# A change to a kernel

A Trainium2 kernel in Tile for eight cores. Each change is traced through the code before it is run; then its result is given, and at the end why.

## The inputs

From the reference program:

~~~python
kernel_name = 'mk_seq_postln_d2_jaxref_r8_0e98e3'
~~~

The reference program's inputs, by name, type and shape, before any split over the cores:

~~~text
L0_attn_x: bfloat16 [8, 256, 256]
L0_attn_w_qkv: bfloat16 [256, 768]
L0_attn_w_out: bfloat16 [256, 256]
L0_attn_ln_scale: bfloat16 [16]
L0_attn_ln_bias: bfloat16 [16]
L0_ffn_w_gate: bfloat16 [1024, 256]
L0_ffn_w_up: bfloat16 [1024, 256]
L0_ffn_w_down: bfloat16 [256, 1024]
L1_attn_wq: bfloat16 [256, 256]
L1_attn_wk: bfloat16 [256, 256]
L1_attn_wv: bfloat16 [256, 256]
L1_attn_wo: bfloat16 [256, 256]
L1_attn_rel_pos: bfloat16 [127, 8]
L1_ffn_router_w: bfloat16 [8, 256]
L1_ffn_w_gate: bfloat16 [8, 256, 176]
L1_ffn_w_up: bfloat16 [8, 256, 176]
L1_ffn_w_down: bfloat16 [8, 176, 256]
L1_ffn_sw_gate: bfloat16 [256, 704]
L1_ffn_sw_up: bfloat16 [256, 704]
L1_ffn_sw_down: bfloat16 [704, 256]
L1_ffn_shared_gate_w: bfloat16 [256]
~~~

## The kernel

This version passes the check below.

~~~python
from contextlib import ExitStack
import ml_dtypes
import numpy as np
import concourse.bass as bass
from concourse import mybir
from concourse.kernels.custom_comms.mesh import tile_mesh_allgather_device
_CORES = ("core_a", "core_b", "hbm")
BF = mybir.dt.bfloat16
F32 = mybir.dt.float32
ACT = mybir.ActivationFunctionType
ALU = mybir.AluOpType
AX = mybir.AxisListType
EPS = 1e-5
LIFT = 70.0
PHASE1 = """
p P 3 p P T p P 2 p P 6 p P a p P a A 3 a a a A A a A a A a A f D A A A f A T T f A A F f F f f q F q q F F F R Q 3 Q 2 Q
"""
PHASE2 = """
a a a a a a a a A a A a A a A a A a m A m A m m A m A m A m A m A m A M m M m M M m M m m M m m M M M M M M
"""
def input_shard_spec():
    return {"L0_attn_x": (_CORES, None, None)}
class _Table:
    def __init__(self):
        self.parts, self.off, self.pos = [], {}, 0
    def add(self, name, arr):
        arr = np.asarray(arr, np.float32)
        full = np.zeros((128, arr.shape[1]), np.float32)
        full[: arr.shape[0]] = arr
        self.parts.append(full)
        self.off[name] = (self.pos, arr.shape[0], arr.shape[1])
        self.pos += arr.shape[1]
    def data(self):
        return np.concatenate(self.parts, 1).astype(ml_dtypes.bfloat16)
def _tables():
    p = np.arange(128)
    d = p % 16
    early, late = _Table(), _Table()
    inv = 1.0 / 10000.0 ** (np.arange(0, 16, 2, dtype=np.float32) / 16)
    ang = np.arange(256, dtype=np.float32)[None, :] * inv[d % 8][:, None]
    early.add("cos", np.cos(ang))
    early.add("sin", np.where(d < 8, 1.0, -1.0)[:, None] * np.sin(ang))
    blk = (p[:, None] // 16 == p[None, :] // 16) / 16.0
    cen = np.eye(128) - blk
    early.add("center", cen)
    early.add("centerp", cen[np.where(d < 8, p + 8, p - 8)])
    early.add("mean", blk)
    early.add("ident", np.eye(128))
    early.add("ident2", 2 * np.eye(128))
    early.add("rep16", np.arange(16)[:, None] == d[None, :])
    early.add("mask2", np.stack([(p % 32) // 16 == v for v in range(2)], 1))
    early.add("mask4", np.stack([(p % 64) // 8 == v for v in range(4)], 1))
    early.add("sign", np.where(p % 64 < 32, 1.0, -1.0)[:, None])
    bound = np.stack([(p % 64 >= 32) & ((p % 32) // 8 == v) for v in range(4)], 1)
    early.add("bound", bound * -1.0 / np.sqrt(8.0) * (1 + 2.0**-7))
    sel = np.zeros((9, 256))
    sel[:8, :128] = np.arange(8)[:, None] == p[None, :] // 16
    sel[8, 128:] = 1
    late.add("sel", 0.5 * sel)
    src = np.clip(318 - np.arange(512), 0, 126)
    late.add("toep", np.arange(127)[:, None] == src[None, :])
    return early, late
def kernel(tc, ins, outs):
    nc = tc.nc
    pe, act, dve, pool = nc.tensor, nc.scalar, nc.vector, nc.gpsimd
    early, late = _tables()
    etab = nc.inline_tensor(early.data(), name="etab")
    ltab = nc.inline_tensor(late.data(), name="ltab")
    with ExitStack() as es:
        W = es.enter_context(tc.tile_pool(name="w", bufs=1))
        S = es.enter_context(tc.tile_pool(name="s", bufs=2))
        R2 = es.enter_context(tc.tile_pool(name="r2", bufs=3))
        R4 = es.enter_context(tc.tile_pool(name="r4", bufs=4))
        PC = es.enter_context(tc.tile_pool(name="pc", bufs=2, space=bass.MemoryType.PSUM))
        phase = es.enter_context(ExitStack())
        pools = {}
        def open_pools(**bufs):
            phase.close()
            for tag, n in bufs.items():
                pools[tag] = phase.enter_context(tc.tile_pool(name="p" + tag, bufs=n, space=bass.MemoryType.PSUM))
        def pa(name, dt=F32, n=1024):
            return pools["a"].tile([128, n], dt, name=name, tag="a")
        def pb(name, dt=F32, n=512):
            return pools["b"].tile([128, n], dt, name=name, tag="b")
        def pc_(name, dt=F32, n=512):
            return PC.tile([128, n], dt, name=name, tag="c")
        open_pools(z=1, b=5)
        pwz = pools["z"].tile([128, 512], F32, name="pwz")
        wz = W.tile([128, 512], BF, name="wz")
        dve.memset(wz[:], 0.0)
        for i in range(10):
            pe.matmul(pwz[:], lhsT=wz[:, 0:128], rhs=wz[:], start=True, stop=True)
        wqkv = W.tile([128, 2, 768], BF, name="wqkv")
        wqs = ins["L0_attn_w_qkv"].rearrange("(k p) e -> p k e", p=128)
        act.dma_start(out=wqkv[:, :, 0:512], in_=wqs[:, :, 0:512])
        xT = W.tile([128, 2, 256], BF, name="xT")
        nc.sync.dma_start_transpose(out=xT[:], in_=ins["L0_attn_x"][0, :, :])
        ct = W.tile([128, early.pos], BF, name="ct")
        nc.sync.dma_start(out=ct[:], in_=etab[:, :])
        act.dma_start(out=wqkv[:, :, 512:768], in_=wqs[:, :, 512:768])
        lnv = W.tile([16, 2], BF, name="lnv")
        act.dma_start(out=lnv[:, 0:1], in_=ins["L0_attn_ln_scale"].rearrange("(p o) -> p o", o=1))
        act.dma_start(out=lnv[:, 1:2], in_=ins["L0_attn_ln_bias"].rearrange("(p o) -> p o", o=1))
        relp = W.tile([127, 8], BF, name="relp")
        act.dma_start(out=relp[:], in_=ins["L1_attn_rel_pos"][:, :])
        lt = W.tile([128, late.pos], BF, name="lt")
        act.dma_start(out=lt[:], in_=ltab[:, :])
        act.preload_act_table_set("natural_log_exp_and_others")
        x = W.tile([128, 2, 256], BF, name="x")
        nc.sync.dma_start(out=x[:], in_=ins["L0_attn_x"].rearrange("o (t p) e -> p (o t) e", p=128))
        wout = W.tile([128, 2, 256], BF, name="wout")
        nc.sync.dma_start(out=wout[:], in_=ins["L0_attn_w_out"].rearrange("(k p) e -> p k e", p=128))
        wgT = W.tile([128, 2, 1024], BF, name="wgT")
        wuT = W.tile([128, 2, 1024], BF, name="wuT")
        wdT = W.tile([128, 8, 256], BF, name="wdT")
        waT = W.tile([128, 4, 2, 256], BF, name="waT")
        for sn, dst in (("L0_ffn_w_gate", wgT), ("L0_ffn_w_up", wuT), ("L0_ffn_w_down", wdT)):
            nc.sync.dma_start_transpose(out=dst[:], in_=ins[sn][:, :])
        for i, n in enumerate(("wq", "wk", "wv", "wo")):
            nc.sync.dma_start_transpose(out=waT[:, i, :, :], in_=ins["L1_attn_" + n][:, :])
        rsg = W.tile([9, 256], BF, name="rsg")
        nc.sync.dma_start(out=rsg[0:8, :], in_=ins["L1_ffn_router_w"][:, :])
        nc.sync.dma_start(out=rsg[8:9, :], in_=ins["L1_ffn_shared_gate_w"].rearrange("(o d) -> o d", o=1))
        wg1 = W.tile([128, 2, 2112], BF, name="wg1")
        wu1 = W.tile([128, 2, 2112], BF, name="wu1")
        for t, en, sn in ((wg1, "L1_ffn_w_gate", "L1_ffn_sw_gate"), (wu1, "L1_ffn_w_up", "L1_ffn_sw_up")):
            for k in range(2):
                nc.sync.dma_start(
                    out=t[:, k, 0:1408].rearrange("p (e i) -> p e i", e=8),
                    in_=ins[en][:, k * 128 : (k + 1) * 128, :].rearrange("e p i -> p e i"),
                )
            nc.sync.dma_start(out=t[:, :, 1408:2112], in_=ins[sn].rearrange("(k p) i -> p k i", p=128))
        wd1 = W.tile([128, 17, 256], BF, name="wd1")
        nc.sync.dma_start(
            out=wd1[:, 0:11, :],
            in_=ins["L1_ffn_w_down"].rearrange("e i h -> (e i) h").rearrange("(p c) h -> p c h", p=128),
        )
        nc.sync.dma_start(out=wd1[:, 11:16, :], in_=ins["L1_ffn_sw_down"][0:640, :].rearrange("(c p) h -> p c h", p=128))
        nc.sync.dma_start(out=wd1[0:64, 16, :], in_=ins["L1_ffn_sw_down"][640:704, :])
        def cst(name, a=0, b=None):
            tab, til = (early, ct) if name in early.off else (late, lt)
            o, rows, cols = tab.off[name]
            return til[0:rows, o + a : o + (cols if b is None else b)]
        ident = cst("ident")
        epsb = W.tile([128, 1], F32, name="epsb")
        dve.memset(epsb[:], EPS)
        lift = W.tile([128, 1], F32, name="lift")
        dve.memset(lift[:], LIFT)
        mhalf = W.tile([128, 1], F32, name="mhalf")
        dve.memset(mhalf[:], -0.5)
        va0 = W.tile([128, 2, 16, 17], BF, name="va0")
        pool.memset(va0[:], 1.0)
        va1 = W.tile([128, 2, 32, 9], BF, name="va1")
        pool.memset(va1[:], 1.0)
        one = W.tile([128, 128], F32, name="one")
        pool.memset(one[:], 1.0)
        msk = W.tile([128, 11], F32, name="msk")
        dve.tensor_copy(msk[:, 0:2], cst("mask2"))
        dve.tensor_scalar(msk[:, 2:6], cst("mask4"), float(1.0 / np.sqrt(8.0)), None, ALU.mult)
        dve.tensor_copy(msk[:, 6:10], cst("bound"))
        dve.tensor_copy(msk[:, 10:11], cst("sign"))
        def feat(src, dst, eng):
            ps = pb("ft", BF, 1024)
            for k in range(2):
                pe.transpose(ps[:, k * 128 : (k + 1) * 128], src[:, k * 128 : (k + 1) * 128], ident)
            v = ps[:, 0:256].rearrange("p (k t) -> p k t", k=2)
            if eng is act:
                act.copy(dst, v)
            else:
                eng.tensor_copy(dst, v)
        def ln_stats(src, eps=EPS):
            st = R2.tile([128, 6], F32, name="st")
            mv = R2.tile([128, 2], F32, name="mv")
            dve.bn_stats(st[:], src)
            dve.bn_aggr(mv[:], st[:])
            ve = R2.tile([128, 1], F32, name="ve")
            dve.tensor_scalar(ve[:], mv[:, 1:2], eps, None, ALU.add)
            rs = R2.tile([128, 1], F32, name="rs")
            pool.tensor_tensor(rs[:], ve[:], mhalf[:], ALU.pow)
            return mv, rs
        def ln_apply(src, stats, name):
            mv, rs = stats
            hi = S.tile([128, 256], BF, name=name)
            dve.tensor_scalar(hi[:], src, mv[:, 0:1], rs[:], ALU.subtract, ALU.mult)
            return hi
        def ln_rest(src, stats, hi, name):
            low = S.tile([128, 256], BF, name=name)
            dve.scalar_tensor_tensor(low[:], src, stats[1][:], hi[:], ALU.mult, ALU.subtract)
            return low
        def spin(n):
            for _ in range(n):
                pe.matmul(pwz[:], lhsT=wz[:, 0:128], rhs=wz[:], start=True, stop=True)
        def residual(ps, parts, lhs=None):
            for i, r in enumerate(parts):
                pe.matmul(ps, lhsT=ident if lhs is None else lhs, rhs=r, start=i == 0, stop=False, skip_group_check=True)
        x1s, x2s, x3s = {}, {}, {}
        lnc = W.tile([128, 2], F32, name="lnc")
        qn = W.tile([128, 2, 256], BF, name="qn")
        km = W.tile([128, 2, 2, 256], BF, name="km")
        def l0_project(t):
            tq = slice(t * 128, (t + 1) * 128)
            pp = pb("pp")
            for g in range(4):
                for k in range(2):
                    pe.matmul(pp[:, g * 128 : (g + 1) * 128], lhsT=wqkv[:, k, g * 128 : (g + 1) * 128], rhs=xT[:, k, tq], start=k == 0, stop=k == 1)
            ppv = pp[:].rearrange("p (g t) -> p g t", g=4)
            yield
            ra = R2.tile([128, 4, 128], BF, name="ra")
            rb = R2.tile([128, 4, 128], BF, name="rb")
            dve.tensor_tensor(ra[:], ppv, cst("cos")[:, tq].unsqueeze(1).broadcast_to([128, 4, 128]), ALU.mult)
            dve.tensor_tensor(rb[:], ppv, cst("sin")[:, tq].unsqueeze(1).broadcast_to([128, 4, 128]), ALU.mult)
            yield
            pc = pc_("pc")
            pe.matmul(pc[:], lhsT=cst("center"), rhs=ra[:].rearrange("p a b -> p (a b)"), start=True, stop=False)
            pe.matmul(pc[:], lhsT=cst("centerp"), rhs=rb[:].rearrange("p a b -> p (a b)"), start=False, stop=True)
            sq = R2.tile([128, 512], BF, name="sq")
            act.square(sq[:], pc[:])
            yield
            pvv = pb("pvv")
            pe.matmul(pvv[:], lhsT=cst("mean"), rhs=sq[:], start=True, stop=True)
            rstd = R2.tile([128, 512], F32, name="rstd")
            act.activation(rstd[:], pvv[:], ACT.Ln, bias=epsb[:])
            act.activation(rstd[:], rstd[:], ACT.Exp, scale=-0.5)
            yield
            tn = R2.tile([128, 512], F32, name="tn")
            dve.scalar_tensor_tensor(tn[:], pc[:], lnc[:, 0:1], rstd[:], ALU.mult, ALU.mult)
            act.activation(qn[:, :, tq], tn[:, 0:256].rearrange("p (a b) -> p a b", a=2), ACT.Identity, bias=lnc[:, 1:2])
            for v in range(2):
                dve.tensor_scalar(km[:, :, v, tq], tn[:, 256:512].rearrange("p (a b) -> p a b", a=2), lnc[:, 1:2], msk[:, v : v + 1], ALU.add, ALU.mult)
            yield
            pv = pb("pv")
            for k in range(2):
                pe.matmul(pv[:, 0:256], lhsT=xT[:, k, tq], rhs=wqkv[:, k, 512:768], start=k == 0, stop=k == 1)
            act.copy(va0[:, t, :, 0:16], pv[:, 0:256].rearrange("p (h d) -> p h d", d=16))
            yield
        def l0_attention(t):
            av = pc_("av")
            nk = t + 1
            hp = 4 // nk
            todo = []
            def scores(g0, X):
                tiles = [pb("sc0_%d" % i) for i in range(2)]
                heads = [[], []]
                for hh in range(hp):
                    g, v = (hh // 2, hh % 2) if t == 0 else (g0, hh)
                    for kc in range(nk):
                        for i in range(2):
                            r = 2 * X + i
                            rows = slice(32 * r, 32 * r + 32)
                            o = (hh * nk + kc) * 128
                            pe.matmul(
                                tiles[i][:, o : o + 128], lhsT=km[rows, g, v, kc * 128 : (kc + 1) * 128],
                                rhs=qn[rows, g, t * 128 : (t + 1) * 128], start=True, stop=True,
                            )
                            heads[i].append((g * 8 + 2 * r + v, kc, o))
                for i in range(2):
                    s2 = R2.tile([128, 512], F32, name="s2")
                    act.square(s2[:], tiles[i][:])
                    s4 = R4.tile([128, 512], BF, name="s4")
                    if t == 1 and i == 1 and X == 1:
                        act.square(s4[:], s2[:])
                    else:
                        dve.tensor_tensor(s4[:], s2[:], s2[:], ALU.mult)
                    s4v = s4[:].rearrange("p (n k c) -> p n k c", k=nk, c=128)[:, :, nk - 1, :]
                    pool.affine_select(s4v, s4v, [[0, 4 // nk], [1, 128]], ALU.is_ge, 0.0, base=0, channel_multiplier=-1)
                    todo.append((s4, heads[i]))
            def sums():
                for _ in range(2):
                    s4, heads = todo.pop(0)
                    for h, kc, o in sorted(heads):
                        pe.matmul(av[:, h * 17 : (h + 1) * 17], lhsT=s4[:, o : o + 128], rhs=va0[:, kc, h, :], start=kc == 0, stop=kc == nk - 1)
            pairs = [(g0, X) for g0 in range(nk) for X in range(2)]
            for i, p in enumerate(pairs):
                scores(*p)
                yield
                if t == 1 and i >= 1:
                    sums()
                    yield
            while todo:
                sums()
                yield
            avv = av[:, 0:272].rearrange("p (h d) -> p h d", d=17)
            rec = R2.tile([128, 16], F32, name="rec")
            dve.reciprocal(rec[:], avv[:, :, 16])
            at = R2.tile([128, 256], BF, name="at")
            dve.tensor_tensor(
                at[:].rearrange("p (h d) -> p h d", d=16), avv[:, :, 0:16], rec[:].unsqueeze(2).broadcast_to([128, 16, 16]), ALU.mult
            )
            yield
            atT = S.tile([128, 2, 128], BF, name="atT")
            feat(at, atT[:], act)
            po = pb("po")
            residual(po[:, 0:256], [x[:, t, :]])
            for k in range(2):
                pe.matmul(po[:, 0:256], lhsT=atT[:, k, :], rhs=wout[:, k, :], start=False, stop=k == 1, skip_group_check=True)
            yield
            st = ln_stats(po[:, 0:256])
            yield
            hi = ln_apply(po[:, 0:256], st, "x1")
            x1s[t] = hi, ln_rest(po[:, 0:256], st, hi, "x1l")
            yield
        rT = W.tile([128, 2, 9], BF, name="rT")
        def router_weights():
            prt = pb("prt", BF, 1024)
            for k in range(2):
                pe.transpose(prt[:, k * 16 : k * 16 + 9], rsg[:, k * 128 : (k + 1) * 128], ident[0:9, 0:9])
            dve.tensor_copy(rT[:], prt[:, 0:32].rearrange("p (k n) -> p k n", k=2)[:, :, 0:9])
            yield
        ebias = W.tile([128, 2, 256], BF, name="ebias")
        def bias_table():
            fcol = W.tile([127, 1], F32, name="fcol")
            dve.reduce_sum(fcol[:], relp[:], axis=AX.X)
            ff = W.tile([127, 128], F32, name="ff")
            dve.tensor_scalar(ff[:], one[0:127, :], fcol[:], 0.125, ALU.mult, ALU.mult)
            fhl = W.tile([127, 2, 128], BF, name="fhl")
            dve.tensor_copy(fhl[:, 0, :], ff[:])
            dve.tensor_tensor(fhl[:, 1, :], ff[:], fhl[:, 0, :], ALU.subtract)
            yield
            pt = pb("pt")
            for i in range(2):
                pe.matmul(pt[:], lhsT=fhl[:, i, :], rhs=cst("toep"), start=i == 0, stop=i == 1)
            yield
            nfmax = W.tile([128, 1], F32, name="nfmax")
            dve.tensor_reduce(nfmax[:], pt[:], AX.X, ALU.max, negate=True)
            skew = W.tile([128, 512], BF, name="skew")
            act.activation(skew[:], pt[:], ACT.Exp, bias=nfmax[:])
            skd = nc.dram_tensor("skew_dram", [129 * 512], BF, kind="Internal")
            nc.sync.dma_start(out=skd[0 : 128 * 512].rearrange("(p c) -> p c", c=512), in_=skew[:])
            for kc in range(2):
                st = 255 - kc * 128
                nc.sync.dma_start(
                    out=ebias[:, kc, :], in_=skd[st : st + 511 * 128].rearrange("(p c) -> p c", c=511)[:, 0:256]
                )
            yield
        def gated(weights, xt, chunks, P, out, pg, pu):
            for ps, w in ((pg, weights[0]), (pu, weights[1])):
                for i, c in enumerate(chunks):
                    for k in range(2):
                        pe.matmul(ps[0:P, i * 128 : (i + 1) * 128], lhsT=w[:, k, c], rhs=xt[:, k, :], start=k == 0, stop=k == 1)
            m = len(chunks) * 128
            th = R2.tile([128, 512], BF, name="th")
            act.activation(th[0:P, 0:m], pg[0:P, 0:m], ACT.Tanh, scale=0.5)
            w = R2.tile([128, 512], BF, name="gw")
            dve.scalar_tensor_tensor(w[0:P, 0:m], th[0:P, 0:m], 1.0, pg[0:P, 0:m], ALU.add, ALU.mult)
            dve.tensor_tensor(out, w[0:P, 0:m], pu[0:P, 0:m], ALU.mult)
        def l0_ffn(t):
            x1, x1l = x1s[t]
            x1T = S.tile([128, 2, 128], BF, name="x1T")
            feat(x1, x1T[:], dve)
            py = pc_("py")
            residual(py[:, 0:256], [x1[:], x1l[:]], cst("ident2"))
            h0 = S.tile([128, 8, 128], BF, name="h0")
            yield
            for c in range(0, 8, 4):
                pg, pu = pb("pg"), pb("pu")
                gated((wgT, wuT), x1T, [slice(i * 128, (i + 1) * 128) for i in range(c, c + 4)], 128, h0[:, c : c + 4, :].rearrange("p a b -> p (a b)"), pg, pu)
                yield
            for c in range(8):
                pe.matmul(py[:, 0:256], lhsT=h0[:, c, :], rhs=wdT[:, c, :], start=False, stop=c == 7, skip_group_check=True)
            yield
            st = ln_stats(py[:, 0:256], 4 * EPS)
            yield
            hi = ln_apply(py[:, 0:256], st, "x2")
            x2s[t] = hi, ln_rest(py[:, 0:256], st, hi, "x2l")
            yield
        qa = W.tile([128, 4, 256], BF, name="qa")
        kb = W.tile([128, 4, 256], BF, name="kb")
        km1 = W.tile([128, 4, 4, 256], BF, name="km1")
        kab = W.tile([128, 2, 4], F32, name="kab")
        kq = W.tile([128, 4], F32, name="kq")
        waD = W.tile([128, 2, 2, 512], BF, name="waD")
        def twice():
            for w in range(2):
                for k in range(2):
                    pool.tensor_copy(
                        waD[:, w, k, :].rearrange("p (a d b) -> p a d b", a=8, d=2),
                        waT[:, w, k, :].rearrange("p (a b) -> p a b", a=8).unsqueeze(2).broadcast_to([128, 8, 2, 32]),
                    )
            yield
        def l1_project(t):
            tq = slice(t * 128, (t + 1) * 128)
            x2T = S.tile([128, 2, 128], BF, name="x2T")
            feat(x2s[t][0], x2T[:], dve)
            yield
            ps = []
            for w in (1, 0):
                ps.append(pb("pkq%d" % w))
                for G in range(4):
                    for k in range(2):
                        pe.matmul(ps[-1][:, G * 128 : (G + 1) * 128], lhsT=waD[:, w, k, G * 128 : (G + 1) * 128], rhs=x2T[:, k, :], start=k == 0, stop=k == 1)
            pkv, pqv = [p[:].rearrange("p (g q) -> p g q", g=4) for p in ps]
            act.copy(kb[:, :, tq], pkv)
            dve.tensor_reduce(kab[:, t, :], pkv, AX.X, ALU.max, apply_absolute_value=True)
            qf = R2.tile([128, 4, 128], BF, name="qf")
            act.copy(qf[:], pqv)
            if t:
                dve.tensor_tensor(kab[:, 0, :], kab[:, 0, :], kab[:, 1, :], ALU.max)
                for a in (32, 96):
                    dve.tensor_copy(kq[a : a + 32, :], kab[a : a + 32, 0, :])
            else:
                dve.tensor_copy(kq[:], one[:, 0:4])
            yield
            pv1 = pb("pv1")
            for k in range(2):
                pe.matmul(pv1[:, 0:256], lhsT=x2T[:, k, :], rhs=waT[:, 2, k, :], start=k == 0, stop=k == 1)
            act.copy(va1[:, t, :, 0:8], pv1[:, 0:256].rearrange("p (h d) -> p h d", d=8))
            dve.scalar_tensor_tensor(qa[:, :, tq], qf[:], msk[:, 10:11], qf[:], ALU.mult, ALU.max)
            for j in range(4):
                dve.tensor_scalar(km1[:, j, :, tq], kb[:, :, tq], msk[:, 2 + j : 3 + j], msk[:, 6 + j : 7 + j], ALU.mult, ALU.add)
                if t and j < 2:
                    dve.tensor_scalar(qa[:, j, :], qa[:, j, :], kq[:, j : j + 1], None, ALU.mult)
            if t:
                for j in range(2, 4):
                    dve.tensor_scalar(qa[:, j, :], qa[:, j, :], kq[:, j : j + 1], None, ALU.mult)
            yield
        def l1_attention(t):
            x2, x2l = x2s[t]
            tq = slice(t * 128, (t + 1) * 128)
            av = pc_("av1")
            todo = []
            def scores(G, jp):
                ps = pa("sc1")
                heads = []
                for hh in range(2):
                    j = 2 * jp + hh
                    for kc in range(2):
                        for i in range(2):
                            rows = slice(64 * i, 64 * i + 64)
                            o = i * 512 + hh * 256
                            if kc == 0:
                                heads.append((8 * G + 4 * i + j, o))
                            pe.matmul(
                                ps[:, o + kc * 128 : o + (kc + 1) * 128], lhsT=km1[rows, j, G, kc * 128 : (kc + 1) * 128],
                                rhs=qa[rows, G, tq], start=True, stop=True,
                            )
                e = R4.tile([128, 1024], BF, name="e")
                act.activation(e[:], ps[:], ACT.Exp, bias=lift[:])
                ev = e[:].rearrange("p (n k q) -> p n k q", n=4, k=2)
                dve.tensor_tensor(ev, ev, ebias[:, :, tq].unsqueeze(1).broadcast_to([128, 4, 2, 128]), ALU.mult)
                todo.append((e, heads))
            def sums():
                e, heads = todo.pop(0)
                for h, o in heads:
                    for kc in range(2):
                        pe.matmul(
                            av[:, h * 9 : (h + 1) * 9], lhsT=e[:, o + kc * 128 : o + (kc + 1) * 128], rhs=va1[:, kc, h, :],
                            start=kc == 0, stop=kc == 1,
                        )
            for i in range(8):
                scores(i // 2, i % 2)
                if i > 1:
                    sums()
                yield
            sums()
            sums()
            yield
            avv = av[:, 0:288].rearrange("p (h d) -> p h d", d=9)
            rec = R2.tile([128, 32], F32, name="rec1")
            dve.tensor_scalar(rec[:], avv[:, :, 8], 1e-30, None, ALU.max)
            dve.reciprocal(rec[:], rec[:])
            at = R2.tile([128, 256], BF, name="at1")
            dve.tensor_tensor(
                at[:].rearrange("p (h d) -> p h d", d=8), avv[:, :, 0:8], rec[:].unsqueeze(2).broadcast_to([128, 32, 8]), ALU.mult
            )
            yield
            atT = S.tile([128, 2, 128], BF, name="at1T")
            feat(at, atT[:], dve)
            po = pb("po1")
            residual(po[:, 0:256], [x2[:], x2l[:]])
            for k in range(2):
                pe.matmul(po[:, 0:256], lhsT=atT[:, k, :], rhs=waT[:, 3, k, :], start=False, stop=k == 1, skip_group_check=True)
            yield
            st = ln_stats(po[:, 0:256])
            yield
            hi = ln_apply(po[:, 0:256], st, "x3")
            x3s[t] = hi, ln_rest(po[:, 0:256], st, hi, "x3l")
            yield
        def moe(t, wide):
            x3, x3l = x3s[t]
            x3T = S.tile([128, 2, 128], BF, name="x3T")
            feat(x3, x3T[:], dve)
            yield
            plg = pb("plg")
            for k in range(2):
                pe.matmul(plg[:, 0:9], lhsT=x3T[:, k, :], rhs=rT[:, k, :], start=k == 0, stop=k == 1)
            lg = R2.tile([128, 9], F32, name="lg")
            dve.tensor_copy(lg[:], plg[:, 0:9])
            mx = R2.tile([128, 8], F32, name="mx")
            dve.max(mx[:], lg[:, 0:8])
            nm = R2.tile([128, 1], F32, name="nm")
            dve.tensor_scalar(nm[:], mx[:, 0:1], -1.0, None, ALU.mult)
            ee = R2.tile([128, 9], F32, name="ee")
            act.activation(ee[:, 8:9], lg[:, 8:9], ACT.Tanh, scale=0.5)
            act.activation(ee[:, 0:8], lg[:, 0:8], ACT.Exp, bias=nm[:])
            yield
            me = R2.tile([128, 8], F32, name="me")
            dd = R2.tile([128, 1], F32, name="dd")
            cb = R2.tile([128, 9], BF, name="cb")
            dve.tensor_scalar(cb[:, 8:9], ee[:, 8:9], 0.5, 0.5, ALU.mult, ALU.add)
            dve.scalar_tensor_tensor(me[:], lg[:, 0:8], mx[:, 1:2], ee[:, 0:8], ALU.is_ge, ALU.mult, accum_out=dd[:])
            rd = R2.tile([128, 1], F32, name="rd")
            dve.reciprocal(rd[:], dd[:])
            dve.tensor_scalar(cb[:, 0:8], me[:], rd[:], None, ALU.mult)
            yield
            pct = pb("pct", BF, 1024)
            pe.transpose(pct[0:9, 0:128], cb[:], ident)
            combT = R2.tile([9, 128], BF, name="combT")
            dve.tensor_copy(combT[:], pct[0:9, 0:128])
            yield
            pcb = pb("pcb")
            for s in range(2):
                pe.matmul(pcb[:, s * 128 : (s + 1) * 128], lhsT=cst("sel", s * 128, (s + 1) * 128), rhs=combT[:], start=True, stop=True)
            cB = S.tile([128, 2, 128], BF, name="cB")
            act.copy(cB[:].rearrange("p a b -> p (a b)"), pcb[:, 0:256])
            yield
            pz = pc_("pz")
            residual(pz[:, 0:256], [x3[:], x3l[:]])
            hp = S.tile([128, 17, 128], BF, name="hp")
            h1 = S.tile([128, 17, 128], BF, name="h1")
            n = 4 if wide else 2
            late = []
            def scale(c0, m, P):
                for a, b, s in ((c0, min(c0 + m, 11), 0), (max(c0, 11), c0 + m, 1)):
                    if b > a:
                        eng = pool if t == 0 or c0 == 4 else dve
                        eng.tensor_tensor(
                            h1[0:P, a:b, :], hp[0:P, a:b, :], cB[0:P, s, :].unsqueeze(1).broadcast_to([P, b - a, 128]), ALU.mult
                        )
            def down(c0, m, P):
                for c in range(c0, c0 + m):
                    pe.matmul(pz[:, 0:256], lhsT=h1[0:P, c, :], rhs=wd1[0:P, c, :], start=False, stop=c == 16, skip_group_check=True)
            for c0 in range(0, 17, n):
                m = min(n, 16 - c0) if c0 < 16 else 1
                P = 128 if c0 < 16 else 64
                cols = [slice(c, 1408, 11) if c < 11 else slice(1408 + (c - 11) * 128, 1408 + (c - 11) * 128 + P) for c in range(c0, c0 + m)]
                if wide:
                    pg = pa("pg")
                    pg, pu = pg[:, 0:512], pg[:, 512:1024]
                else:
                    pg = pb("pgb")
                    pg, pu = pg[:, 0:256], pg[:, 256:512]
                gated((wg1, wu1), x3T, cols, P, hp[0:P, c0 : c0 + m, :].rearrange("p a b -> p (a b)"), pg, pu)
                scale(c0, m, P)
                if len(late) > (0 if wide else 1):
                    down(*late.pop(0))
                late.append((c0, m, P))
                yield
            while late:
                down(*late.pop(0))
            yield
            x4 = ln_apply(pz[:, 0:256], ln_stats(pz[:, 0:256]), "x4")
            every = W.tile([128, 8, 256], BF, name="every%d" % t)
            tile_mesh_allgather_device(tc, every[:], x4[:], "R p f -> S p R f", replica_groups=[list(range(8))])
            nc.sync.dma_start(out=outs[0].rearrange("r (t p) e -> p r t e", p=128)[:, :, t, :], in_=every[:])
            yield
        def run(make, text):
            live = {}
            for c in text.split():
                if c.isdigit():
                    spin(int(c))
                    continue
                if c not in live:
                    live[c] = make[c]()
                assert next(live[c], "end") != "end", c
            for c, g in live.items():
                assert next(g, "end") == "end", c
        ET = mybir.EngineType
        with tc.manual_schedule(engines={ET.PE, ET.Activation, ET.DVE, ET.Pool}):
            pln = pb("pln")
            pe.matmul(pln[:, 0:2], lhsT=cst("rep16"), rhs=lnv[:, :], start=True, stop=True)
            dve.tensor_copy(lnc[:], pln[:, 0:2])
            run(
                {
                    "p": lambda: l0_project(0), "P": lambda: l0_project(1), "a": lambda: l0_attention(0), "A": lambda: l0_attention(1),
                    "f": lambda: l0_ffn(0), "F": lambda: l0_ffn(1), "q": lambda: l1_project(0), "Q": lambda: l1_project(1),
                    "T": bias_table, "R": router_weights, "D": twice,
                },
                PHASE1,
            )
            open_pools(a=2, b=2)
            run(
                {
                    "a": lambda: l1_attention(0), "A": lambda: l1_attention(1), "m": lambda: moe(0, False), "M": lambda: moe(1, True),
                },
                PHASE2,
            )
~~~

## The check

Each version is built for the chip and then run in the instruction-level simulator with its race detector on. The run must end, and the outputs must be finite and agree with the reference within bounds. A version can fail by a data race, a semaphore race, a deadlock, NaN or inf, wrong values, a read of memory that it has not written, or a refusal by the build. The simulator fills memory that was never written with NaN and refuses most reads of bytes that still belong to an earlier tile. Tile gives a tile its slot at its first write; tiles of one tag take their slots in the order in which the code first writes them, while other ready work may be reordered; a deadlock over slots is found when the kernel is built. The race detector takes semaphore waits and drains, with what follows from them, as order. Queue order serves between TensorE's matmuls and transposes, except in the row-tile case below; on another engine it does not order a compute instruction's write after an earlier compute instruction's read, whatever the distance. It also counts as data races, when nothing orders them, two engines on one PSUM bank and 32-partition quadrant, reads included; two matmuls from different row tiles of one tiling mode into one bank and quadrant; and two Pool instructions in which different Q7 cores both read or both write the same 16 partitions, the cores being counted from each operand's start partition. A wait on an engine's compute instruction covers its earlier compute instructions. Most reads of SBUF or PSUM bytes last written under another tensor's name are refused, padding included.

## Change 1, to the kernel above

~~~diff
--- before.py
+++ after.py
@@ -13,7 +13,7 @@
 EPS = 1e-5
 LIFT = 70.0
 PHASE1 = """
-p P 3 p P T p P 2 p P 6 p P a p P a A 3 a a a A A a A a A a A f D A A A f A T T f A A F f F f f q F q q F F F R Q 3 Q 2 Q
+p P p P p P p P p P p P a a a A a a A A a A a A a A f A A A T T T A f f A A F f f f q F F F q q F F R Q Q Q D
 """
 PHASE2 = """
 a a a a a a a a A a A a A a A a A a m A m A m m A m A m A m A m A m A M m M m M M m M m m M m m M M M M M M
@@ -565,22 +565,21 @@
             for c, g in live.items():
                 assert next(g, "end") == "end", c
         ET = mybir.EngineType
-        with tc.manual_schedule(engines={ET.PE, ET.Activation, ET.DVE, ET.Pool}):
-            pln = pb("pln")
-            pe.matmul(pln[:, 0:2], lhsT=cst("rep16"), rhs=lnv[:, :], start=True, stop=True)
-            dve.tensor_copy(lnc[:], pln[:, 0:2])
-            run(
-                {
-                    "p": lambda: l0_project(0), "P": lambda: l0_project(1), "a": lambda: l0_attention(0), "A": lambda: l0_attention(1),
-                    "f": lambda: l0_ffn(0), "F": lambda: l0_ffn(1), "q": lambda: l1_project(0), "Q": lambda: l1_project(1),
-                    "T": bias_table, "R": router_weights, "D": twice,
-                },
-                PHASE1,
-            )
-            open_pools(a=2, b=2)
-            run(
-                {
-                    "a": lambda: l1_attention(0), "A": lambda: l1_attention(1), "m": lambda: moe(0, False), "M": lambda: moe(1, True),
-                },
-                PHASE2,
-            )
+        pln = pb("pln")
+        pe.matmul(pln[:, 0:2], lhsT=cst("rep16"), rhs=lnv[:, :], start=True, stop=True)
+        dve.tensor_copy(lnc[:], pln[:, 0:2])
+        run(
+            {
+                "p": lambda: l0_project(0), "P": lambda: l0_project(1), "a": lambda: l0_attention(0), "A": lambda: l0_attention(1),
+                "f": lambda: l0_ffn(0), "F": lambda: l0_ffn(1), "q": lambda: l1_project(0), "Q": lambda: l1_project(1),
+                "T": bias_table, "R": router_weights, "D": twice,
+            },
+            PHASE1,
+        )
+        open_pools(a=2, b=2)
+        run(
+            {
+                "a": lambda: l1_attention(0), "A": lambda: l1_attention(1), "m": lambda: moe(0, False), "M": lambda: moe(1, True),
+            },
+            PHASE2,
+        )
~~~

### Trace

1. The diff, in order.
- Hunk 1 rewrites `PHASE1`. The digit tokens (`spin`) are gone, the `p`/`P`, `a`/`A`, `f`/`F`, `q`/`Q` interleaving changes, the three `T` become adjacent, and `D` moves from before the first `q` to the last token. It touches the order of first writes for tag `b` (5 slots), and the SBUF tiles `waD`, `ebias` and `rT`.
- Hunk 2 removes `with tc.manual_schedule(engines={ET.PE, ET.Activation, ET.DVE, ET.Pool})` and dedents its body. The statements inside are the same. `PHASE2` is unchanged.

2. Does the token text still satisfy `run`, which asserts that each `next` yields and that every generator then ends?
- `l0_project` has 6 yields; the text has six `p` and six `P`.
- `l0_attention(0)`: `pairs` has 2 entries (2 yields), `todo` holds 4 (2 more), then division, output, statistics and apply, for 8. The `a` tokens come in groups of 3, 2, 1, 1, 1, which is 8.
- `l0_attention(1)`: 4 score yields, 3 `sums` yields inside the loop, 1 after it, and 4 at the tail, for 12. The `A` groups are 1, 2, 1, 1, 1, 3, 1, 2, which is 12.
- `l0_ffn` has 6 yields; `f` comes as 1+2+3 and `F` as 1+3+2.
- `l1_project` has 3; `q` is 1+2 and `Q` is 3. `T` is 3, `R` is 1, `D` is 1.
No assertion fires.

3. Are the Python dictionaries filled before use? `x1s[0]` is set in the eighth `a`, ahead of the first `f`. `x1s[1]` is set in the twelfth `A`, ahead of the first `F`. `x2s[0]` is set in the sixth `f`, ahead of the first `q`, and `x2s[1]` in the sixth `F`, ahead of `Q`. All keys exist, so tracing does not stop there.

4. Do the removed `spin` calls carry any value? They write `pwz` from `wz`, and nothing reads `pwz`. The ten opening matmuls remain. The loss concerns only PE activity, which the Trainium skill links to the clock gate, not to results.

5. Do tags `c` and `s4` still fit? For `c`, `pc` of t=0 is read last by the `tn` instruction in the fifth `p`, and `pc` of t=1 likewise in the fifth `P`. `av(0)` is first written in the third `a`, after both. `av(1)` follows in the third `A`. `py(0)` in the first `f` needs the slot of `av(0)`, whose last read was in the fifth `a`. `py(1)` in the first `F` takes the slot of `av(1)`, whose reader, the division, is already written. No cycle appears. For `s4` (4 slots), two `a` trips fill 4; the third `a` consumes 2 before the first `A` writes 2 more. `todo` in t=1 never holds more than 4 entries, and the earlier ones have been consumed by then. The slots turn over.

6. Does tag `b` fit in 5 slots? `pln` is released by its copy to `lnc`. Score tiles come two at a time and are released by `act.square`. `pg` and `pu` are released by `gated`. In `l1_project`, `pkq1` and `pkq0` are live together and are read by the copies in the same step. With `pt` or `prt` alongside, each waits only on readers written earlier. No holding cycle is visible in this order.

7. Does dropping the manual schedule lose a semaphore? Dependencies in the tiles are tracked from the order in which instructions are written, and waits are generated from them. Other ready work may be reordered, but not past a tracked dependency. The DRAM scratch `skd` is written and then read by sync DMAs exactly as before, and that code was already outside the listed engines. No wait in the printed lines was attached to the removed block.

8. Who writes `waD`, and when relative to its readers? The only writer is in `twice`: `pool.tensor_copy(waD[:, w, k, :]..., waT[:, w, k, :]...)`, four copies for w, k in {0,1}. The only reader is in `l1_project`: `lhsT=waD[:, w, k, G * 128 : (G + 1) * 128]`, 16 matmuls per t.

9. Walk the tail of the text: `F f f f q F F F q q F F R Q Q Q D`.
- The first `q` transposes `x2s[0]` into `x2T` and yields.
- The second `q` emits 16 matmuls, starting with w=1, G=0, k=0, reading `waD[:, 1, 0, 0:128]`.
- The second `Q` emits the same reads for t=1.
- `D` comes after the third `Q`, so the generator `twice` is created and advanced only there.
In the former text `D` stood before the first `q`, so its four copies came first.

10. Could something else make the bytes valid? `waD` is declared `W.tile([128, 2, 2, 512], BF, name="waD")`, with no memset and no DMA into it. `twice` is entered only from `run`, on the token `D`. The generator body does not execute before its first `next`.

11. Could the scheduler, now free of the manual order, move the Pool copies ahead of the matmuls? Dependencies follow the written order. With the read written first and the write later, the tracked relation is write-after-read, so the copies must wait for the matmuls. Freedom to reorder works only among independent instructions and cannot turn this into read-after-write.

12. How does it surface? At the second `q` the matmul names a tile that has had no first write, hence no slot with contents of its own. Either that read is refused as one of an unwritten tile, or it takes NaN fill or another tile's bytes. NaN would pass on through `kb` and `qa`, but the unwritten read precedes it. A slot deadlock at build is less direct, since nothing competes for the single `waD` slot.

13. `rT` from `R` is read only in `moe`, in phase 2, and `ebias` from `T` only in `l1_attention`; both are written before phase 2. `waD` is thus the only order fault found. It is certain on every schedule and comes ahead of any effect on values. The forecast is a failure through a read of memory that was never written.

Verdict before the run: it reads memory that it has not written, or goes out of bounds (chance of passing: 3 in 100).

### Result

The version read memory that it had not written, or went out of bounds.

~~~text
concourse.bass_interp.WorkerFailure: Worker process crashed during simulation: 1 (exit code 1), 2 (exit code 1), 3 (exit code 1), 4 (exit code 1), 5 (exit code 1), 6 (exit code 1), 7 (exit code 1), 8 (exit code 1)
Worker 1 raised RuntimeError: Attempt to read data for sbuf tensor waD_200 (id: 40) accessed memory that's uninitialized
(The other workers' errors are in this exception's `raised`, and on stderr.)
~~~

## Trying a fix

Step 9 found it. The message's `waD_200` is the `waD` tile, the `RuntimeError` quoted is worker 1's, and all 8 workers crashed. The token `D`, which change 1 put last in `PHASE1`, must come before the first `q`; its former place, after the first `f`, serves.

~~~diff
--- before.py
+++ after.py
@@ -14,5 +14,5 @@
 LIFT = 70.0
 PHASE1 = """
-p P p P p P p P p P p P a a a A a a A A a A a A a A f A A A T T T A f f A A F f f f q F F F q q F F R Q Q Q D
+p P p P p P p P p P p P a a a A a a A A a A a A a A f D A A A T T T A f f A A F f f f q F F F q q F F R Q Q Q
 """
 PHASE2 = """
~~~

`D` still occurs once, so `twice` still yields once, but its four copies now precede the 16 `waD` matmuls of each `l1_project`. They wait for the transposed loads of `waT` and take no rotating slot. `rT` and `ebias` are still written before `PHASE2`. The remaining risk is a second fault hidden by the first, in the freed schedule, most likely over slots or a race; the slot counts of tags `b`, `c` and `s4` make that unlikely. Chance of passing: 88 in 100.

The patched version passed the check.

The run confirms the moved `D` as the cure; the patched version was not run on a chip. The patch adds no order beyond what the reads need, and gives up only the late place of `D`. The try's "must come before the first `q`" is too strict: the first `q` only builds `x2T`, so a `D` between the first and the second `q` would also precede every read of `waD`.

## Why change 1 failed

The deciding rule is Tile's: it orders accesses to a tile by the order in which the code writes them, so a write that follows a read waits for it and cannot supply it. Before the change, the place of `D` in `PHASE1` protected these reads.

A chip would be harmed too (not run): the projections would multiply by whatever bytes `waD`'s slot held, because the code puts no write before the read.

The trace in hindsight. The forecast was right, by the true cause. Steps 8 to 10 decided it, and they hold.

Step 12 left the form open between a refused read and NaN fill; the message shows the refusal, in simulation, so the build did not stop it. Step 11's reading, that a freed scheduler cannot turn the order round, fits the message. The patched version also lacks `tc.manual_schedule` and the spins, so the doubts of steps 4 to 7 close for the simulator, with `D` at its new place.

To carry over. When a change reorders the tokens that drive generators, list for each tile that generators share the tokens at which it is written and the tokens at which it is read, and check that every write whose bytes a read needs comes before that read in the text.
